# A change to a kernel

A Trainium2 kernel in raw Bass. Each change is traced through the code before it is run; then its result is given, and at the end why.

## The inputs

From the reference program:

~~~python
kernel_name = 'mk_flamingo_gated_d1_seqx_r8_348f5e'
~~~

The reference program's inputs, by name, type and shape:

~~~text
x: float32 [8, 128, 256]
ctx_2048: float32 [8, 128, 256]
g_xattn: float32 [1]
g_ffn: float32 [1]
L0_xattn_ssm_kernel: float32 [16, 256]
L0_xattn_D: float32 [16]
L0_ffn_router_w: float32 [256, 8]
L0_ffn_router_b: float32 [8]
L0_ffn_expert_w: float32 [8, 256, 256]
L0_ffn_expert_b: float32 [8, 256]
L0_ffn_out_w: float32 [256, 256]
L0_ffn_out_b: float32 [256]
~~~

## The kernel

This version passes the check below. Parts that the changes do not touch are left out, as marked.

~~~python
from contextlib import ExitStack
import concourse.bass as bass
from concourse import mybir
F32 = mybir.dt.float32
F32R = mybir.dt.float32r
U32 = mybir.dt.uint32
ALU = mybir.AluOpType
ACT = mybir.ActivationFunctionType
P = 128
HD = 8
HB = HD // 2
EPS = 1e-5
RING = 4
SLOTS = 8
RAW = 4
LOADS = 4
TOEP = ((0, 1), (1, 3), (4, 4), (8, 4), (12, 4))
BY_VECTOR = (0, 8, 13, 15, 18, 23, 24, 28, 30)
HALVED_BY_DVE, HALVED_BY_POOL = (1, 2, 3, 4, 5), (6, 7)
WARM_UP = (12, 1, 6, 1, 5, 5)
SUMS = (16, 18, 19, 21)
HALVES = (15, 15, 17)
ZTS = (27, 29, 30, 31)
ROUTER_SPLIT = 27
X_SCALES, X1_SCALES = 13, 27
ROUTER_REL = 15
WREL = (16, 18, 24, 29)
LATE_SUMS = (1, 2, 3, 4)
LATE_SPLIT = 5
LATE_ZTS = (10, 10, 12, 12)
LATE_ROUTE = 13
MIXED = (13, 15, 19, 21, 23, 25, 29)
PROJECTED = 5
def flamingo_kernel(nc, x, ctx_in, g_xattn, g_ffn, ssm_kernel, ssm_d, router_w, router_b, expert_w, expert_b,
                    out_w, out_b, out):
    B, S, L = x.shape
    H = ssm_kernel.shape[0]
    E = expert_w.shape[0]
    C = L // P
    G = 2
    BG = B // G
    CB = C * BG
    NP = HD * HD - HB * HB
    NPU = HB * HD
    BL = B // LOADS
    EP = E // 2
    assert S == P and H * HD == P and L == C * P and C == 2 and E * 4 * L * 4 <= 16 * 2048
    with ExitStack() as stack:
        def sb(name, shape, dt=F32):
            return stack.enter_context(nc.sbuf_tensor(name, shape, dt))
        def sem(name):
            return stack.enter_context(nc.semaphore(name))
# ... lines 53 to 59 left out
        zq_t = sb("zq_t", [P, G * CB * HD * P])
# ... lines 61 to 65 left out
        mix_t = sb("mix_t", [P, BG * L])
# ... lines 67 to 72 left out
        rw_t = sb("rw_t", [P, C * E])
        rwlast = sb("rwlast", [P, E])
        rw_hi = sb("rw_hi", [P, C * E], F32R)
        rw_lo = sb("rw_lo", [P, C * E], F32R)
        ident = sb("ident", [P, P])
        dcol = sb("dcol", [H, 1])
        gains = sb("gains", [P, 2])
        tgains = sb("tgains", [P, 2])
        halfg = sb("halfg", [P, 2])
        neghalf = sb("neghalf", [P, BG])
        stats = sb("stats", [P, BG * 6])
        mv = sb("mv", [P, BG * 2])
        negmean = sb("negmean", [P, 2 * B])
# ... lines 86 to 88 left out
        shift = sb("shift", [P, 2 * B])
        qscale = sb("qscale", [P, B])
# ... lines 91 to 101 left out
        scratch = nc.dram_tensor("kpad_dram", [H, L + P], F32, kind="Internal").ap()
        xv = x_t[:, :].rearrange("p (b l) -> p b l", b=B)
        cv = ctx_t[:, :].rearrange("p (b l) -> p b l", b=B)
        qv = q_t[:, :].rearrange("p (b l) -> p b l", b=B)
        ctxT = ctxT_t[:, :].rearrange("p (g c b n) -> p g c b n", g=G, c=C, b=BG)
        qT = qT_t[:, :].rearrange("p (g c b n) -> p g c b n", g=G, c=C, b=BG)
        ctxTm = ctxT_t[:, :].rearrange("p (g a n) -> p g a n", g=G, a=CB)
        qTm = qT_t[:, :].rearrange("p (g a n) -> p g a n", g=G, a=CB)
        kv = kv_t[:, :].rearrange("p (s a n) -> p s a n", s=SLOTS, a=CB)
        toep = toep_t[:, :].rearrange("p (h l) -> p h l", h=H)
        zq = zq_t[:, :].rearrange("p (g a i n) -> p g a i n", g=G, a=CB, i=HD)
        w_hi = w_hi_t[:, :].rearrange("p (c e n) -> p c e n", c=C, e=E)
        w_lo = w_lo_t[:, :].rearrange("p (c e n) -> p c e n", c=C, e=E)
        zT_hi = zT_hi_t[:, :].rearrange("p (b c n) -> p b c n", b=B, c=C)
        zT_lo = zT_lo_t[:, :].rearrange("p (b c n) -> p b c n", b=B, c=C)
        raw = ctx_t[:, :].rearrange("p (r c n) -> p r c n", r=RAW, c=C)
        wlast = wlast_t[:, :].rearrange("p (e n) -> p e n", e=E)
        mix = mix_t[:, :].rearrange("p (s n) -> p s n", s=BG)
        taps, kpad = mix_t[0:H, 0:L], mix_t[0:H, L:2 * L + P]
        mixT_hi = mixT_hi_t[:, :].rearrange("p (s n) -> p s n", s=2)
        mixT_lo = mixT_lo_t[:, :].rearrange("p (s n) -> p s n", s=2)
        ow_hi = ow_hi_t[:, :].rearrange("p (c n) -> p c n", c=C)
        ow_lo = ow_lo_t[:, :].rearrange("p (c n) -> p c n", c=C)
        ow = ow_t[:, :].rearrange("p (c n) -> p c n", c=C)
        last_mixT = zq_t[:, 0:C * P]
# ... lines 127 to 134 left out
        mvv = mv[:, :].rearrange("p (b k) -> p b k", k=2)
        ring = [stack.enter_context(nc.psum_tensor(f"ring{i}", [P, 512], F32)) for i in range(RING)]
        red = [stack.enter_context(nc.psum_tensor(f"red{i}", [P, 512], F32)) for i in range(2)]
        zbank = stack.enter_context(nc.psum_tensor("zbank", [P, 512], F32))
        obank = stack.enter_context(nc.psum_tensor("obank", [P, 512], F32))
        zbanks = (zbank, red[1])
        taps_in = sem("taps_in")
        scratch_written = sem("scratch_written")
        gains_in = sem("gains_in")
        context_in = [sem(f"context_in{i}") for i in range(LOADS)]
        x_in = [sem(f"x_in{i}") for i in range(LOADS)]
        toeplitz_in = [sem(f"toeplitz_in{i}") for i in range(len(TOEP))]
        router_in = sem("router_in")
        router_bias_in = sem("router_bias_in")
# ... lines 149 to 154 left out
        zeroed = sem("zeroed")
        constants_ready = sem("constants_ready")
        identity_ready = sem("identity_ready")
# ... lines 158 to 162 left out
        shifts_ready = sem("shifts_ready")
        router_relative = sem("router_relative")
        weights_relative = sem("weights_relative")
        weights_low_ready = sem("weights_low_ready")
        ones_ready = sem("ones_ready")
        bias_added = sem("bias_added")
        context_transposed = sem("context_transposed")
        queries_transposed = sem("queries_transposed")
        convolved = sem("convolved")
        summed = sem("summed")
        zT_ready = sem("zT_ready")
        logits_ready = sem("logits_ready")
        logit_rows_ready = sem("logit_rows_ready")
        experts_ready = sem("experts_ready")
        mixture_transposed = sem("mixture_transposed")
        projected = sem("projected")
        tanh_ready = sem("tanh_ready")
        context_evacuated = sem("context_evacuated")
        act_queries_evacuated = sem("act_queries_evacuated")
        means_ready = sem("means_ready")
        squares_ready = sem("squares_ready")
        late_queries_ready = sem("late_queries_ready")
        z_ready = sem("z_ready")
        z_high_ready = sem("z_high_ready")
        weights_high_ready = sem("weights_high_ready")
        out_weights_high_ready = sem("out_weights_high_ready")
        logits_evacuated = sem("logits_evacuated")
        logit_rows_evacuated = sem("logit_rows_evacuated")
        gap_tanh_ready = sem("gap_tanh_ready")
        gelu_ready = sem("gelu_ready")
        mixture_high_ready = sem("mixture_high_ready")
        taps_reversed = sem("taps_reversed")
        dve_products_ready = sem("dve_products_ready")
        dve_halved = sem("dve_halved")
        row_stats_ready = sem("row_stats_ready")
        moments_ready = sem("moments_ready")
        first_variances_ready = sem("first_variances_ready")
        first_query_scales_ready = sem("first_query_scales_ready")
        first_queries_ready = sem("first_queries_ready")
# ... lines 202 to 213 left out
        mixed_in = sem("mixed_in")
        out_weights_low_ready = sem("out_weights_low_ready")
        mixture_low_ready = sem("mixture_low_ready")
        y_ready = sem("y_ready")
        block = stack.enter_context(nc.Block())
        BLOCKS = [(b, k) for k in range(EP) for b in range(BG)] + [(b, k) for b in range(BG, B) for k in range(EP)]
        def due(schedule, n):
            return [i for i, at in enumerate(schedule) if at == n]
        def added(b, k):
            return 2 * BLOCKS.index((b, k)) + 2
        def rows(src, b0, n):
            return src[b0:b0 + n].rearrange("b s l -> s b l")
        def load(eng, dst, src, done, i):
            eng.dma_start(dst[:, BL * i:BL * (i + 1), :], rows(src, BL * i, BL)).then_inc(done[i], 16)
        def everywhere(src, offset, n):
            return bass.AP(src.tensor, offset, [[0, P], [1, n]])
        def backwards(tensor, width, offset):
            return bass.AP(tensor, offset + P - 1, [[width, P], [P, C], [-1, P]])
        def raw_weights(sp, e):
            if e >= RAW:
                sp.wait_ge(weights_high_ready, e - RAW + 1)
                sp.wait_ge(weights_low_ready, e - RAW + 1)
            sp.dma_start(raw[:, e % RAW], expert_w[e].rearrange("(c p) n -> p c n", c=C)).then_inc(weights_in[e], 16)
        def raw_bias(sp, e):
            sp.wait_ge(weights_in[e], 16)
            sp.dma_start(raw[P - 1:P, e % RAW, 1, :], expert_b[e:e + 1, :]).then_inc(bias_in[e], 16)
        @block.sync
        def _(sp):
            sp.dma_start(taps[:, :], ssm_kernel).then_inc(taps_in, 16)
            sp.dma_start(dcol[:, :], ssm_d.rearrange("(h a) -> h a", a=1)).then_inc(taps_in, 16)
            sp.wait_ge(taps_reversed, 1)
            sp.wait_ge(constants_ready, 1)
            sp.dma_start(scratch, kpad[:, :]).then_inc(scratch_written, 16)
            for i in range(2, LOADS):
                load(sp, cv, ctx_in, context_in, i)
            sp.wait_ge(scratch_written, 16)
            for i, (h, n) in enumerate(TOEP):
                src = bass.AP(scratch.tensor, h * (P + L), [[1, P], [P + L, n], [1, L]])
                sp.dma_start(toep[:, h:h + n, :], src).then_inc(toeplitz_in[i], 16)
            for i in range(2, LOADS):
                load(sp, xv, x, x_in, i)
            sp.dma_start(wlast, bass.AP(expert_w.tensor, (L - 1) * L,
                                        [[0, P], [L * L, E], [1, L]])).then_inc(last_rows_in, 16)
            sp.dma_start(rw, router_w.rearrange("(c p) n -> p c n", c=C)).then_inc(router_in, 16)
            sp.dma_start(rwlast[:, :], everywhere(router_w, (L - 1) * E, E)).then_inc(router_in, 16)
            sp.dma_start(obias[:, :], everywhere(out_b, 0, L)).then_inc(out_bias_in, 16)
            sp.dma_start(ow, out_w.rearrange("(c p) n -> p c n", c=C)).then_inc(out_weights_in, 16)
            sp.wait_ge(router_in, 32)
            sp.dma_start(rw_t[P - 1:P, E:2 * E], router_b.rearrange("(a n) -> a n", a=1)).then_inc(router_bias_in, 16)
            sp.wait_ge(context_transposed, B // BL)
            for e in range(RAW):
                raw_weights(sp, e)
            for e in range(RAW):
                raw_bias(sp, e)
            raw_weights(sp, RAW)
            for e in range(RAW + 1, E):
                raw_weights(sp, e)
                raw_bias(sp, e - 1)
            raw_bias(sp, E - 1)
            for b in range(B):
                sp.wait_ge(y_ready, b + 1)
                sp.dma_start(out[b], xv[:, b, :]).then_inc(results_out, 16)
            sp.wait_ge(results_out, 16 * B)
        def by_vector(n):
            return n in BY_VECTOR
        def products(eng, n, done):
            g, h = divmod(n, H)
            if n % H < 2:
                eng.wait_ge(context_evacuated, (g + 1) * (BG // BL))
            if n >= SLOTS:
                eng.wait_ge(convolved, n - SLOTS + 1)
            head = ctxTm[:, g, :, HD * h:HD * (h + 1)]
            lower = head[:, :, 0:HB]
            upper = head[:, :, HB:HD]
            dst = kv[:, n % SLOTS]
            eng.tensor_tensor(dst[:, :, 0:NPU].rearrange("p a (i j) -> p a i j", i=HB),
                              lower.unsqueeze(3).to_broadcast([P, CB, HB, HD]),
                              head.unsqueeze(2).to_broadcast([P, CB, HB, HD]), ALU.mult)
            eng.tensor_tensor(dst[:, :, NPU:NP].rearrange("p a (i j) -> p a i j", i=HB),
                              upper.unsqueeze(3).to_broadcast([P, CB, HB, HB]),
                              upper.unsqueeze(2).to_broadcast([P, CB, HB, HB]), ALU.mult).then_inc(done, 1)
        def halve_sum(eng, b, done):
            eng.wait_ge(read_out, (b // BG + 1) * H)
            terms = zq[:, b // BG, :, :, :].rearrange("p (c b) i n -> p c b (i n)", c=C)[:, :, b % BG, :]
            eng.tensor_tensor(terms[:, :, 0:HB * P], terms[:, :, 0:HB * P], terms[:, :, HB * P:HD * P],
                              ALU.add).then_inc(done, 1)
        @block.gpsimd
        def _(pool):
            def inverse_std(n):
                pool.tensor_tensor(rstd[:, BG * n:BG * (n + 1)], vareps[:, BG * n:BG * (n + 1)], neghalf[:, :],
                                   ALU.pow).then_inc(inverse_std_ready, 1)
            def scales(n):
                own = slice(BG * n, BG * (n + 1))
                pool.wait_ge(squares_ready, BG * n)
                pool.tensor_scalar(vareps[:, own], sumsq[:, own], 1.0 / L, EPS, ALU.mult,
                                   ALU.add).then_inc(variances_ready, 1)
                pool.wait_ge(variances_ready, n)
                inverse_std(n)
                pool.wait_ge(inverse_std_ready, n + 1)
                scale = rstd[:, own]
                if n == 1:
                    pool.wait_ge(tanh_ready, 1)
                    scale = qscale[:, own]
                    pool.tensor_scalar(scale, rstd[:, own], tgains[:, 0:1], None,
                                       ALU.mult).then_inc(late_query_scales_ready, 1)
                    pool.wait_ge(late_query_scales_ready, 1)
                pool.tensor_tensor(shift[:, own], negmean[:, own], scale, ALU.mult).then_inc(shifts_ready, 1)
            def relative(e):
                if e == 0:
                    pool.wait_ge(last_rows_in, 16)
                pool.wait_ge(bias_in[e], 16)
                r = e % RAW
                pool.tensor_tensor(raw[:, r, 0, :], raw[:, r, 0, :], wlast[:, e, :], ALU.subtract)
                pool.tensor_tensor(raw[0:P - 1, r, 1, :], raw[0:P - 1, r, 1, :], wlast[0:P - 1, e, :],
                                   ALU.subtract).then_inc(weights_relative, 1)
            def weights_low(e):
                pool.wait_ge(weights_high_ready, e + 1)
                pool.tensor_tensor(w_lo[:, :, e, :], raw[:, e % RAW], w_hi[:, :, e, :].bitcast(F32),
                                   ALU.subtract).then_inc(weights_low_ready, 1)
            pool.memset(kpad[:, L:L + P], 0.0).then_inc(constants_ready, 1)
            pool.memset(ident[:, :], 0.0).then_inc(zeroed, 1)
            pool.wait_ge(zeroed, 1)
            pool.affine_select(out=ident[:, :], in_=ident[:, :], compare_op=ALU.not_equal, fill=1.0, base=0,
                               pattern=[[-1, P]], channel_multiplier=1).then_inc(identity_ready, 1)
            pool.memset(neghalf[:, :], -0.5).then_inc(zeroed, 1)
            pool.iota(eids[:, :], pattern=[[1, E]], base=0, channel_multiplier=0,
                      allow_small_or_imprecise_dtypes=True).then_inc(constants_ready, 1)
            pool.wait_ge(zeroed, 2)
            for n in range(2 * H):
                if not by_vector(n):
                    products(pool, n, pool_products_ready)
                if n == 1:
                    pool.wait_ge(first_variances_ready, 1)
                    inverse_std(0)
                if n == X_SCALES:
                    scales(1)
                if n == ROUTER_REL:
                    pool.wait_ge(router_bias_in, 16)
                    pool.tensor_tensor(rw[:, 0], rw[:, 0], rwlast[:, :], ALU.subtract)
                    pool.tensor_tensor(rw[0:P - 1, 1], rw[0:P - 1, 1], rwlast[0:P - 1, :],
# ... lines 354 to 358 left out
                if n == ZTS[0] - 1:
                    pool.wait_ge(queries_transposed, LOADS)
                    pool.memset(qv[:, :, L - 1:L], 1.0).then_inc(ones_ready, 1)
                if n == X1_SCALES:
# ... lines 363 to 375 left out
            for b in range(B):
                if b == 0:
                    pool.wait_ge(gain_terms_ready, 3)
                pool.wait_ge(z_ready, b + 1)
                pool.tensor_tensor(xv[:, b, :], xv[:, b, :], obias[:, :], ALU.add).then_inc(bias_added, 1)
        @block.scalar
        def _(act):
            act.preload_act_table(ACT.Gelu_apprx_tanh)
            for i in range(2):
                load(act, cv, ctx_in, context_in, i)
            for i in range(2):
                load(act, xv, x, x_in, i)
            act.dma_start(gains[:, 0:1], everywhere(g_xattn, 0, 1)).then_inc(gains_in, 16)
            act.dma_start(gains[:, 1:2], everywhere(g_ffn, 0, 1)).then_inc(gains_in, 16)
            def evacuate(dst, banks, ready, done, i):
                act.wait_ge(ready, i + 1)
                g, k = divmod(i, BG // BL)
                act.activation(dst[:, g, :, BL * k:BL * (k + 1), :].rearrange("p c b n -> p c (b n)"),
                               banks[i % 2][:, :].rearrange("p (c n) -> p c n", c=C), ACT.Copy).then_inc(done, 1)
            def statistics(n):
                b, calls = n % B, n - BG
                if n >= B:
                    act.wait_ge(x1_ready, b + 1)
                elif b % BL == 0:
                    act.wait_ge(x_in[b // BL], 16)
                act.activation(junk[:, 0:L], xv[:, b, :], ACT.Identity, scale=-1.0 / L,
                               accum_out=negmean[:, n:n + 1]).then_inc(means_ready, 1)
                act.wait_ge(means_ready, calls + 1)
                if calls:
                    act.wait_ge(squares_ready, calls)
                act.activation(junk[:, L:2 * L], xv[:, b, :], ACT.Square, bias=negmean[:, n:n + 1],
                               accum_out=sumsq[:, n:n + 1]).then_inc(squares_ready, 1)
            def queries(i):
                act.wait_ge(shifts_ready, 1)
                for b in range(BL * i, BL * (i + 1)):
                    act.activation(backwards(q_t, B * L, b * L), xv[:, b, :].rearrange("p (c n) -> p c n", c=C),
                                   ACT.Identity, scale=qscale[:, b:b + 1],
                                   bias=shift[:, b:b + 1]).then_inc(late_queries_ready, 1)
            def split_weights(e):
                act.wait_ge(weights_relative, e + 1)
                act.activation(w_hi[:, :, e, :], raw[:, e % RAW], ACT.Copy).then_inc(weights_high_ready, 1)
            def projection_high():
                act.wait_ge(out_weights_in, 16)
                act.activation(ow_hi_t[:, :], ow_t[:, :], ACT.Copy).then_inc(out_weights_high_ready, 1)
            def normalise(b):
                if b % BG == 0:
                    act.wait_ge(shifts_ready, 2 + b // BG)
                    act.wait_ge(ones_ready, 1)
                act.activation(qv[:, b, 0:L - 1], xv[:, b, 0:L - 1], ACT.Identity, scale=rstd[:, B + b:B + b + 1],
                               bias=shift[:, B + b:B + b + 1]).then_inc(z_ready, 1)
            def z_high(b):
                act.wait_ge(zT_ready, b + 1)
                act.activation(zT_hi[:, b].rearrange("p c n -> p (c n)"), zbanks[b % 2][:, 0:L],
                               ACT.Copy).then_inc(z_high_ready, 1)
            def route(g):
                act.wait_ge(logits_ready, g + 1)
                act.activation(lgT_sb[:, :], red[0][0:E, :], ACT.Copy).then_inc(logits_evacuated, 1)
            def route_columns(g):
                act.wait_ge(logit_rows_ready, g + 1)
                if g:
                    act.wait_ge(gates_ready, g)
                act.activation(lg[:, :], red[1][:, 0:BG * E], ACT.Copy).then_inc(logit_rows_evacuated, 1)
            def route_gap(g):
                act.wait_ge(gap_ready, g + 1)
                act.activation(tgap[:, :], gap[:, :], ACT.Tanh, scale=0.5).then_inc(gap_tanh_ready, 1)
            def activate(n):
                for e, m in ((0, 1), (1, 1)) if n == len(BLOCKS) - 1 else ((0, 2),):
                    act.wait_ge(experts_ready, n + e + 1)
                    y = ring[(n + e) % RING][:, 0:L * m]
                    act.activation(y, y, ACT.Gelu_apprx_tanh).then_inc(gelu_ready, 1)
            def mixed(b):
                act.wait_ge(mixture_transposed, b + 1)
                if b >= 2:
                    act.wait_ge(projected, b - 1)
                act.activation(mixT_hi[:, b % 2], obank[:, 0:C * P], ACT.Copy).then_inc(mixture_high_ready, 1)
            for i in range(2):
                evacuate(ctxT, red, context_transposed, context_evacuated, i)
            act.wait_ge(gains_in, 32)
            act.activation(tgains[:, :], gains[:, :], ACT.Tanh).then_inc(tanh_ready, 1)
            for i in range(2, LOADS):
                evacuate(ctxT, red, context_transposed, context_evacuated, i)
            evacuate(qT, (zbank, obank), queries_transposed, act_queries_evacuated, 0)
            for b in range(BG, B):
                statistics(b)
            for i in range(2, LOADS):
                queries(i)
            for i in range(2, LOADS):
                evacuate(qT, (zbank, obank), queries_transposed, act_queries_evacuated, i)
# ... lines 464 to 510 left out
            act.wait_ge(mixture_transposed, B)
            act.activation(last_mixT[:, 0:P], obank[:, 0:P], ACT.Copy).then_inc(mixture_high_ready, 1)
        @block.tensor
        def _(pe):
            pe.wait_ge(identity_ready, 1)
            def warm_up(n, bank):
                for _ in range(n):
                    pe.transpose(bank[:, 0:P], ident[:, :], ident[:, :])
            def transposed(src, banks, produced, i):
                for c in range(C):
                    for b in range(BL):
                        last = pe.transpose(banks[i % 2][:, P * (BL * c + b):P * (BL * c + b + 1)],
                                            src[:, BL * i + b, P * c:P * (c + 1)], ident[:, :])
                last.then_inc(produced, 1)
            def context(i):
                pe.wait_ge(context_in[i], 16)
                if i >= 2:
                    pe.wait_ge(context_evacuated, i - 1)
                transposed(cv, red, context_transposed, i)
            def queries(i):
                if i < 2:
                    pe.wait_ge(first_queries_ready, BL * (i + 1))
                else:
                    pe.wait_ge(late_queries_ready, BL * (i - 1))
                if i == 2:
                    pe.wait_ge(act_queries_evacuated, 1)
                if i == 3:
                    pe.wait_ge(dve_queries_evacuated, 1)
                transposed(qv, (zbank, obank), queries_transposed, i)
            def ring_free(n):
                last = n - RING
                if last >= 2 * H:
                    pe.wait_ge(mixed_in, 2 * (last - 2 * H + 1))
                elif last >= 0:
                    pe.wait_ge(read_out, last + 1)
            def convolve(n):
                g, h = divmod(n, H)
                for i, (first, _) in enumerate(TOEP):
                    if n == first:
                        pe.wait_ge(toeplitz_in[i], 16)
                if by_vector(n):
                    pe.wait_ge(dve_products_ready, BY_VECTOR.index(n) + 1)
                else:
                    pe.wait_ge(pool_products_ready, n + 1 - sum(by_vector(m) for m in range(n)))
                ring_free(n)
                half = BG * NP
                y = ring[n % RING]
                src = kv[:, n % SLOTS].rearrange("p (c b) n -> p c (b n)", c=C)
                within, before = toep[:, h, P:2 * P], toep[:, h, 0:P]
                pe.matmul(y[:, 0:half], within, src[:, 0], start=True, stop=True)
                pe.matmul(y[:, half:2 * half], before, src[:, 0], start=True, stop=False)
                pe.matmul(y[:, half:2 * half], within, src[:, 1], start=False, stop=True).then_inc(convolved, 1)
            def sum_channels(b):
                g = b // BG
# ... lines 565 to 584 left out
            def z_transposed(b):
                pe.wait_ge(z_ready, b + 1)
                if b >= 2:
                    pe.wait_ge(z_low_ready, b - 1)
                for c in range(C):
                    last = pe.transpose(zbanks[b % 2][:, P * c:P * (c + 1)], qv[:, b, P * c:P * (c + 1)], ident[:, :])
                last.then_inc(zT_ready, 1)
            def route_logits(g):
                pe.wait_ge(router_split_ready, 2)
                pe.wait_ge(z_low_ready, BG * (g + 1))
                pe.wait_ge(x1_ready, BG * (g + 1))
                own = slice(BG * g, BG * (g + 1))
                for c in range(C):
                    for n, (w, z) in enumerate(((rw_hi, zT_hi), (rw_hi, zT_lo), (rw_lo, zT_hi))):
                        last = pe.matmul(red[0][0:E, :], w[:, E * c:E * (c + 1)], z[:, own, c, :],
                                         start=(c == 0 and n == 0), stop=(c == C - 1 and n == 2))
                last.then_inc(logits_ready, 1)
            def route_rows(g):
                pe.wait_ge(logits_evacuated, g + 1)
                for b in range(BG):
                    last = pe.transpose(red[1][:, E * b:E * (b + 1)], lgT_sb[:, P * b:P * (b + 1)], ident[0:E, 0:E])
                last.then_inc(logit_rows_ready, 1)
# ... lines 607 to 624 left out
            def mix_transposed(b):
                pe.wait_ge(mixed_in, added(b, EP - 1))
                if b:
                    pe.wait_ge(mixture_low_ready, b)
                else:
                    pe.wait_ge(act_queries_evacuated, LOADS - 1)
                for c in range(C):
                    last = pe.transpose(obank[:, P * c:P * (c + 1)], mix[:, b % BG, P * c:P * (c + 1)], ident[:, :])
                last.then_inc(mixture_transposed, 1)
            def last_mixture():
                pe.wait_ge(mixture_low_ready, B - 1)
                for c in range(C):
                    pe.wait_ge(mixed_in, 2 * len(BLOCKS) + c)
                    pe.transpose((obank, red[1])[c][:, 0:P], mix[:, (B - 1) % BG, P * c:P * (c + 1)],
                                 ident[:, :]).then_inc(mixture_transposed, 1)
                pe.wait_ge(y_ready, B - 1)
                pe.wait_ge(mixture_high_ready, B)
                pe.matmul(zbank[:, 0:L], last_mixT[:, 0:P], ow[:, 0, :], start=True, stop=False)
                pe.wait_ge(mixture_low_ready, B)
                pe.matmul(zbank[:, 0:L], last_mixT[:, P:2 * P], ow[:, 1, :], start=False,
                          stop=True).then_inc(projected, 1)
            def project(b):
                if b == 0:
                    pe.wait_ge(out_weights_low_ready, 1)
                if b:
                    pe.wait_ge(y_ready, b)
                pe.wait_ge(mixture_low_ready, b + 1)
                for c in range(C):
                    hi, lo = mixT_hi[:, b % 2, P * c:P * (c + 1)], mixT_lo[:, b % 2, P * c:P * (c + 1)]
                    pe.matmul(zbank[:, 0:L], hi, ow_hi[:, c, :], start=(c == 0), stop=False)
                    pe.matmul(zbank[:, 0:L], hi, ow_lo[:, c, :], start=False, stop=False)
                    last = pe.matmul(zbank[:, 0:L], lo, ow_hi[:, c, :], start=False, stop=(c == C - 1))
                last.then_inc(projected, 1)
            warm_up(WARM_UP[0], ring[RING - 1])
            for i in range(LOADS):
                context(i)
                warm_up(WARM_UP[i + 1], ring[RING - 1])
            for n in range(2 * H):
                convolve(n)
                if n == 0:
                    queries(0)
                    queries(1)
                if n == 14:
                    queries(2)
                if n == 15:
                    queries(3)
                for i in due(SUMS, n):
                    sum_channels(i)
# ... lines 673 to 696 left out
        def _(dve):
            def statistics(b):
                dve.bn_stats(stats[:, 6 * b:6 * (b + 1)], xv[:, b, :]).then_inc(row_stats_ready, 1)
                dve.wait_ge(row_stats_ready, b + 1)
                dve.bn_aggr(mvv[:, b, :], stats[:, 6 * b:6 * (b + 1)]).then_inc(moments_ready, 1)
            def query_scales():
                dve.wait_ge(inverse_std_ready, 1)
                dve.wait_ge(tanh_ready, 1)
                dve.tensor_scalar(qscale[:, 0:BG], rstd[:, 0:BG], tgains[:, 0:1], None,
                                  ALU.mult).then_inc(first_query_scales_ready, 1)
            def evacuate_queries():
                dve.wait_ge(queries_transposed, 2)
                dve.tensor_copy(qT[:, 0, :, BL:BG, :].rearrange("p c b n -> p c (b n)"),
                                obank[:, :].rearrange("p (c n) -> p c n", c=C)).then_inc(dve_queries_evacuated, 1)
            def queries(i):
                dve.wait_ge(first_query_scales_ready, 1)
                for b in range(BL * i, BL * (i + 1)):
                    dve.tensor_scalar(backwards(q_t, B * L, b * L), xv[:, b, :].rearrange("p (c n) -> p c n", c=C),
                                      mvv[:, b, 0:1], qscale[:, b:b + 1], ALU.subtract,
                                      ALU.mult).then_inc(first_queries_ready, 1)
            def query_products(n):
                g, h = divmod(n, H)
                if h == 0:
                    dve.wait_ge(act_queries_evacuated, 2 * g + 1)
                    dve.wait_ge(dve_queries_evacuated, 1)
                dve.wait_ge(convolved, n + 1)
                y = ring[n % RING][:, 0:CB * NP].rearrange("p (a n) -> p a n", a=CB)
                rows_lo = y[:, :, 0:NPU].rearrange("p a (i j) -> p a i j", i=HB)
                rows_hi = y[:, :, NPU:NP].rearrange("p a (i j) -> p a i j", i=HB)
                q = qTm[:, g, :, HD * h:HD * (h + 1)]
                dst = zq[:, g, :, :, HD * h:HD * (h + 1)]
                dve.tensor_tensor(dst[:, :, 0:HB, :], rows_lo, q[:, :, 0:HB].unsqueeze(3).to_broadcast([P, CB, HB, HD]),
                                  ALU.mult)
                q_hi = q[:, :, HB:HD].unsqueeze(3).to_broadcast([P, CB, HB, HB])
                dve.tensor_tensor(dst[:, :, HB:HD, HB:HD], rows_hi, q_hi, ALU.mult)
                dve.tensor_tensor(dst[:, :, HB:HD, 0:HB], rows_lo[:, :, :, HB:HD].rearrange("p a i j -> p a j i"), q_hi,
                                  ALU.mult).then_inc(read_out, 1)
            def residual(b):
                dve.wait_ge(summed, b + 1)
                row = xv[:, b, :].rearrange("p (c n) -> p c n", c=C)
                dve.tensor_tensor(row, backwards(red[b % 2], 512, 0), row, ALU.add).then_inc(x1_ready, 1)
            def z_low(b):
                dve.wait_ge(z_high_ready, b + 1)
                dve.tensor_tensor(zT_lo[:, b].rearrange("p c n -> p (c n)"), zbanks[b % 2][:, 0:L],
                                  zT_hi[:, b].rearrange("p c n -> p (c n)").bitcast(F32),
                                  ALU.subtract).then_inc(z_low_ready, 1)
            def projection_low():
                dve.wait_ge(out_weights_high_ready, 1)
                dve.tensor_tensor(ow_lo_t[:, :], ow_t[:, :], ow_hi_t[:, :].bitcast(F32),
                                  ALU.subtract).then_inc(out_weights_low_ready, 1)
            def mix_low(b):
                dve.wait_ge(mixture_high_ready, b + 1)
                dve.tensor_tensor(mixT_lo[:, b % 2], obank[:, 0:C * P], mixT_hi[:, b % 2].bitcast(F32),
                                  ALU.subtract).then_inc(mixture_low_ready, 1)
            def router_split():
                dve.wait_ge(router_relative, 1)
                dve.tensor_copy(rw_hi[:, :], rw_t[:, :]).then_inc(router_split_ready, 1)
                dve.wait_ge(router_split_ready, 1)
                dve.tensor_tensor(rw_lo[:, :], rw_t[:, :], rw_hi[:, :].bitcast(F32),
                                  ALU.subtract).then_inc(router_split_ready, 1)
# ... lines 757 to 790 left out
            def accumulate(n, b, k):
# ... lines 792 to 797 left out
                for e in range(2):
                    gate = gates[:, b, 2 * k + e:2 * k + e + 1]
                    if n == len(BLOCKS) - 1 and e == 1:
                        dve.wait_ge(gelu_ready, n + 2)
                        dve.wait_ge(mixed_in, 2 * n + 1)
                        for c in range(C):
                            half = acc[:, P * c:P * (c + 1)]
                            dve.scalar_tensor_tensor(out=half, in0=ring[(n + 1) % RING][:, P * c:P * (c + 1)],
                                                     scalar=gate, in1=half, op0=ALU.mult, op1=ALU.add).then_inc(mixed_in, 1)
                    elif k == 0 and e == 0:
                        dve.tensor_scalar(acc, ring[n % RING][:, 0:L], gate, None, ALU.mult).then_inc(mixed_in, 1)
                    else:
                        dve.wait_ge(mixed_in, 2 * n + 1 if e else added(b, k - 1))
                        dve.scalar_tensor_tensor(out=acc, in0=ring[n % RING][:, L * e:L * (e + 1)], scalar=gate,
                                                 in1=acc, op0=ALU.mult, op1=ALU.add).then_inc(mixed_in, 1)
            def finish(b):
                dve.wait_ge(projected, b + 1)
                dve.wait_ge(bias_added, b + 1)
                dve.tensor_tensor(xv[:, b, :], zbank[:, 0:L], xv[:, b, :], ALU.add).then_inc(y_ready, 1)
            dve.wait_ge(taps_in, 32)
            dve.tensor_copy(kpad[:, 0:L - 1], bass.AP(mix_t, L - 1, [[BG * L, H], [-1, L - 1]]))
            dve.tensor_tensor(kpad[:, L - 1:L], taps[:, 0:1], dcol[:, :], ALU.add).then_inc(taps_reversed, 1)
            for b in range(BG):
                if b % BL == 0:
                    dve.wait_ge(x_in[b // BL], 16)
                statistics(b)
            dve.wait_ge(moments_ready, BG)
            dve.tensor_scalar(vareps[:, 0:BG], mvv[:, :, 1], EPS, None, ALU.add).then_inc(first_variances_ready, 1)
            products(dve, 0, dve_products_ready)
            query_scales()
            queries(0)
            queries(1)
            evacuate_queries()
            for n in range(2 * H):
                if by_vector(n + 3):
                    products(dve, n + 3, dve_products_ready)
                query_products(n)
                for i in due(HALVES, n):
# ... lines 836 to 844 left out
            projection_low()
            dve.tensor_scalar(halfg[:, 0:1], tgains[:, 1:2], 0.5, None, ALU.mult).then_inc(gain_terms_ready, 1)
            dve.tensor_scalar(halfg[:, 1:2], tgains[:, 1:2], -0.5, None, ALU.mult).then_inc(gain_terms_ready, 1)
            dve.wait_ge(out_bias_in, 16)
            dve.tensor_scalar(obias[:, :], obias[:, :], tgains[:, 1:2], None, ALU.mult).then_inc(gain_terms_ready, 1)
            residual(BG)
            choose(0)
# ... lines 852 to 870 left out
_INS = ["x", "ctx_2048", "g_xattn", "g_ffn", "L0_xattn_ssm_kernel", "L0_xattn_D", "L0_ffn_router_w", "L0_ffn_router_b",
        "L0_ffn_expert_w", "L0_ffn_expert_b", "L0_ffn_out_w", "L0_ffn_out_b"]
def kernel(**inputs):
# ... lines 874 to 879 left out
    for name in _INS:
        a = _np.ascontiguousarray(inputs[name])
        arrays[f"in_{name}"] = a
        args.append(nc.dram_tensor(f"in_{name}", a.shape, _mybir.dt.from_np(a.dtype), kind="ExternalInput").ap())
    shape = inputs["x"].shape
    args.append(nc.dram_tensor("out_0", shape, _mybir.dt.float32, kind="ExternalOutput").ap())
# ... lines 886 to 889 left out
~~~

## The check

Each version is built for the chip and then run in the instruction-level simulator with its race detector on. The run must end, and the outputs must be finite and agree with the reference within bounds. A version can fail by a data race, a semaphore race, a deadlock, NaN or inf, wrong values, a read of memory that it has not written, or a refusal by the build. The simulator fills memory that was never written with NaN and refuses most reads of bytes that still belong to an earlier tile.

## Change 1, to the kernel above

~~~diff
--- before.py
+++ after.py
@@ -14,8 +14,11 @@
 SLOTS = 8
 RAW = 4
 LOADS = 4
-TOEP = ((0, 1), (1, 3), (4, 4), (8, 4), (12, 4))
-BY_VECTOR = (0, 8, 13, 15, 18, 23, 24, 28, 30)
+HEADS = (1, 2, 3, 0, 4, 5, 6, 7, 8, 9, 10, 11, 12, 13, 14, 15)
+DIRECT = 3
+LATE_CONTEXT = (3, 4)
+TOEP = ((0, 1), (4, 4), (8, 4), (12, 4))
+BY_VECTOR = (2, 8, 13, 15, 18, 23, 24, 28, 30)
 HALVED_BY_DVE, HALVED_BY_POOL = (1, 2, 3, 4, 5), (6, 7)
 WARM_UP = (12, 1, 6, 1, 5, 5)
 SUMS = (16, 18, 19, 21)
@@ -76,6 +79,7 @@
         rw_lo = sb("rw_lo", [P, C * E], F32R)
         ident = sb("ident", [P, P])
         dcol = sb("dcol", [H, 1])
+        drow = sb("drow", [P, H])
         gains = sb("gains", [P, 2])
         tgains = sb("tgains", [P, 2])
         halfg = sb("halfg", [P, 2])
@@ -109,6 +113,7 @@
         qTm = qT_t[:, :].rearrange("p (g a n) -> p g a n", g=G, a=CB)
         kv = kv_t[:, :].rearrange("p (s a n) -> p s a n", s=SLOTS, a=CB)
         toep = toep_t[:, :].rearrange("p (h l) -> p h l", h=H)
+        hankel = zq_t[:, 0:DIRECT * L].rearrange("p (h l) -> p h l", h=DIRECT)
         zq = zq_t[:, :].rearrange("p (g a i n) -> p g a i n", g=G, a=CB, i=HD)
         w_hi = w_hi_t[:, :].rearrange("p (c e n) -> p c e n", c=C, e=E)
         w_lo = w_lo_t[:, :].rearrange("p (c e n) -> p c e n", c=C, e=E)
@@ -117,6 +122,7 @@
         raw = ctx_t[:, :].rearrange("p (r c n) -> p r c n", r=RAW, c=C)
         wlast = wlast_t[:, :].rearrange("p (e n) -> p e n", e=E)
         mix = mix_t[:, :].rearrange("p (s n) -> p s n", s=BG)
+        antident = mix_t[:, 3 * L:3 * L + P]
         taps, kpad = mix_t[0:H, 0:L], mix_t[0:H, L:2 * L + P]
         mixT_hi = mixT_hi_t[:, :].rearrange("p (s n) -> p s n", s=2)
         mixT_lo = mixT_lo_t[:, :].rearrange("p (s n) -> p s n", s=2)
@@ -139,6 +145,8 @@
         obank = stack.enter_context(nc.psum_tensor("obank", [P, 512], F32))
         zbanks = (zbank, red[1])
         taps_in = sem("taps_in")
+        hankel_in = sem("hankel_in")
+        skips_in = sem("skips_in")
         scratch_written = sem("scratch_written")
         gains_in = sem("gains_in")
         context_in = [sem(f"context_in{i}") for i in range(LOADS)]
@@ -166,7 +174,9 @@
         weights_low_ready = sem("weights_low_ready")
         ones_ready = sem("ones_ready")
         bias_added = sem("bias_added")
+        hankel_causal = sem("hankel_causal")
         context_transposed = sem("context_transposed")
+        flipped = sem("flipped")
         queries_transposed = sem("queries_transposed")
         convolved = sem("convolved")
         summed = sem("summed")
@@ -177,6 +187,7 @@
         mixture_transposed = sem("mixture_transposed")
         projected = sem("projected")
         tanh_ready = sem("tanh_ready")
+        before_ready = sem("before_ready")
         context_evacuated = sem("context_evacuated")
         act_queries_evacuated = sem("act_queries_evacuated")
         means_ready = sem("means_ready")
@@ -192,6 +203,8 @@
         gelu_ready = sem("gelu_ready")
         mixture_high_ready = sem("mixture_high_ready")
         taps_reversed = sem("taps_reversed")
+        within_ready = sem("within_ready")
+        first_shifts_ready = sem("first_shifts_ready")
         dve_products_ready = sem("dve_products_ready")
         dve_halved = sem("dve_halved")
         row_stats_ready = sem("row_stats_ready")
@@ -217,6 +230,8 @@
         y_ready = sem("y_ready")
         block = stack.enter_context(nc.Block())
         BLOCKS = [(b, k) for k in range(EP) for b in range(BG)] + [(b, k) for b in range(BG, B) for k in range(EP)]
+        def item(n):
+            return n // H, HEADS[n % H]
         def due(schedule, n):
             return [i for i, at in enumerate(schedule) if at == n]
         def added(b, k):
@@ -227,6 +242,8 @@
             eng.dma_start(dst[:, BL * i:BL * (i + 1), :], rows(src, BL * i, BL)).then_inc(done[i], 16)
         def everywhere(src, offset, n):
             return bass.AP(src.tensor, offset, [[0, P], [1, n]])
+        def flipped_heads(part, i, n):
+            return bass.AP((zbank, obank)[part], P * i + P - 1, [[512, P], [P, n], [-1, P]])
         def backwards(tensor, width, offset):
             return bass.AP(tensor, offset + P - 1, [[width, P], [P, C], [-1, P]])
         def raw_weights(sp, e):
@@ -241,6 +258,12 @@
         def _(sp):
             sp.dma_start(taps[:, :], ssm_kernel).then_inc(taps_in, 16)
             sp.dma_start(dcol[:, :], ssm_d.rearrange("(h a) -> h a", a=1)).then_inc(taps_in, 16)
+            for i in range(1, 2):
+                load(sp, xv, x, x_in, i)
+            sp.dma_start(hankel, bass.AP(ssm_kernel.tensor, HEADS[0] * L - (P - 1),
+                                         [[1, P], [L, DIRECT], [1, L]])).then_inc(hankel_in, 16)
+            sp.dma_start(gains[:, 0:1], everywhere(g_xattn, 0, 1)).then_inc(gains_in, 16)
+            sp.dma_start(gains[:, 1:2], everywhere(g_ffn, 0, 1)).then_inc(gains_in, 16)
             sp.wait_ge(taps_reversed, 1)
             sp.wait_ge(constants_ready, 1)
             sp.dma_start(scratch, kpad[:, :]).then_inc(scratch_written, 16)
@@ -277,8 +300,8 @@
         def by_vector(n):
             return n in BY_VECTOR
         def products(eng, n, done):
-            g, h = divmod(n, H)
-            if n % H < 2:
+            g, h = item(n)
+            if n % H < DIRECT:
                 eng.wait_ge(context_evacuated, (g + 1) * (BG // BL))
             if n >= SLOTS:
                 eng.wait_ge(convolved, n - SLOTS + 1)
@@ -335,16 +358,22 @@
             pool.wait_ge(zeroed, 1)
             pool.affine_select(out=ident[:, :], in_=ident[:, :], compare_op=ALU.not_equal, fill=1.0, base=0,
                                pattern=[[-1, P]], channel_multiplier=1).then_inc(identity_ready, 1)
+            pool.memset(antident, 0.0).then_inc(zeroed, 1)
             pool.memset(neghalf[:, :], -0.5).then_inc(zeroed, 1)
+            pool.wait_ge(zeroed, 2)
+            pool.affine_select(out=antident, in_=antident, compare_op=ALU.not_equal, fill=1.0, base=1 - P,
+                               pattern=[[1, P]], channel_multiplier=1).then_inc(identity_ready, 1)
             pool.iota(eids[:, :], pattern=[[1, E]], base=0, channel_multiplier=0,
                       allow_small_or_imprecise_dtypes=True).then_inc(constants_ready, 1)
-            pool.wait_ge(zeroed, 2)
+            pool.wait_ge(zeroed, 3)
+            pool.wait_ge(hankel_in, 16)
+            pool.affine_select(out=hankel[:, :, 0:P], in_=hankel[:, :, 0:P], compare_op=ALU.is_ge, fill=0.0, base=1 - P,
+                               pattern=[[0, DIRECT], [1, P]], channel_multiplier=1).then_inc(hankel_causal, 1)
+            pool.wait_ge(first_variances_ready, 1)
+            inverse_std(0)
             for n in range(2 * H):
                 if not by_vector(n):
                     products(pool, n, pool_products_ready)
-                if n == 1:
-                    pool.wait_ge(first_variances_ready, 1)
-                    inverse_std(0)
                 if n == X_SCALES:
                     scales(1)
                 if n == ROUTER_REL:
@@ -381,12 +410,11 @@
         @block.scalar
         def _(act):
             act.preload_act_table(ACT.Gelu_apprx_tanh)
+            for i in range(1):
+                load(act, xv, x, x_in, i)
             for i in range(2):
                 load(act, cv, ctx_in, context_in, i)
-            for i in range(2):
-                load(act, xv, x, x_in, i)
-            act.dma_start(gains[:, 0:1], everywhere(g_xattn, 0, 1)).then_inc(gains_in, 16)
-            act.dma_start(gains[:, 1:2], everywhere(g_ffn, 0, 1)).then_inc(gains_in, 16)
+            act.dma_start(drow[:, :], everywhere(ssm_d, 0, H)).then_inc(skips_in, 16)
             def evacuate(dst, banks, ready, done, i):
                 act.wait_ge(ready, i + 1)
                 g, k = divmod(i, BG // BL)
@@ -405,8 +433,15 @@
                     act.wait_ge(squares_ready, calls)
                 act.activation(junk[:, L:2 * L], xv[:, b, :], ACT.Square, bias=negmean[:, n:n + 1],
                                accum_out=sumsq[:, n:n + 1]).then_inc(squares_ready, 1)
+            def before():
+                act.wait_ge(flipped, 2)
+                act.activation(toep[:, HEADS[0]:HEADS[0] + DIRECT, 0:P], flipped_heads(1, 0, DIRECT),
+                               ACT.Copy).then_inc(before_ready, 1)
             def queries(i):
-                act.wait_ge(shifts_ready, 1)
+                if i < 2:
+                    act.wait_ge(first_shifts_ready, 1)
+                else:
+                    act.wait_ge(shifts_ready, 1)
                 for b in range(BL * i, BL * (i + 1)):
                     act.activation(backwards(q_t, B * L, b * L), xv[:, b, :].rearrange("p (c n) -> p c n", c=C),
                                    ACT.Identity, scale=qscale[:, b:b + 1],
@@ -448,13 +483,15 @@
                 if b >= 2:
                     act.wait_ge(projected, b - 1)
                 act.activation(mixT_hi[:, b % 2], obank[:, 0:C * P], ACT.Copy).then_inc(mixture_high_ready, 1)
+            act.wait_ge(gains_in, 32)
+            act.activation(tgains[:, :], gains[:, :], ACT.Tanh).then_inc(tanh_ready, 1)
             for i in range(2):
                 evacuate(ctxT, red, context_transposed, context_evacuated, i)
-            act.wait_ge(gains_in, 32)
-            act.activation(tgains[:, :], gains[:, :], ACT.Tanh).then_inc(tanh_ready, 1)
+            before()
+            queries(1)
+            evacuate(qT, (zbank, obank), queries_transposed, act_queries_evacuated, 0)
             for i in range(2, LOADS):
                 evacuate(ctxT, red, context_transposed, context_evacuated, i)
-            evacuate(qT, (zbank, obank), queries_transposed, act_queries_evacuated, 0)
             for b in range(BG, B):
                 statistics(b)
             for i in range(2, LOADS):
@@ -528,15 +565,22 @@
                     pe.wait_ge(context_evacuated, i - 1)
                 transposed(cv, red, context_transposed, i)
             def queries(i):
-                if i < 2:
-                    pe.wait_ge(first_queries_ready, BL * (i + 1))
+                if i == 0:
+                    pe.wait_ge(within_ready, DIRECT)
+                    pe.wait_ge(before_ready, 1)
+                    pe.wait_ge(first_queries_ready, BL)
                 else:
-                    pe.wait_ge(late_queries_ready, BL * (i - 1))
+                    pe.wait_ge(late_queries_ready, BL * i)
                 if i == 2:
                     pe.wait_ge(act_queries_evacuated, 1)
                 if i == 3:
                     pe.wait_ge(dve_queries_evacuated, 1)
                 transposed(qv, (zbank, obank), queries_transposed, i)
+            def flip(part):
+                for i in range(DIRECT):
+                    last = pe.matmul((zbank, obank)[part][:, P * i:P * (i + 1)], antident,
+                                     hankel[:, i, P * part:P * (part + 1)], start=True, stop=True)
+                last.then_inc(flipped, 1)
             def ring_free(n):
                 last = n - RING
                 if last >= 2 * H:
@@ -544,9 +588,12 @@
                 elif last >= 0:
                     pe.wait_ge(read_out, last + 1)
             def convolve(n):
-                g, h = divmod(n, H)
+                g, h = item(n)
+                if n < DIRECT:
+                    pe.wait_ge(before_ready, 1)
+                    pe.wait_ge(within_ready, n + 1)
                 for i, (first, _) in enumerate(TOEP):
-                    if n == first:
+                    if n < H and h == first:
                         pe.wait_ge(toeplitz_in[i], 16)
                 if by_vector(n):
                     pe.wait_ge(dve_products_ready, BY_VECTOR.index(n) + 1)
@@ -656,14 +703,20 @@
                     last = pe.matmul(zbank[:, 0:L], lo, ow_hi[:, c, :], start=False, stop=(c == C - 1))
                 last.then_inc(projected, 1)
             warm_up(WARM_UP[0], ring[RING - 1])
-            for i in range(LOADS):
+            for i in range(2):
                 context(i)
                 warm_up(WARM_UP[i + 1], ring[RING - 1])
+            pe.wait_ge(identity_ready, 2)
+            pe.wait_ge(hankel_causal, 1)
+            for part in range(2):
+                flip(part)
+            warm_up(WARM_UP[3], ring[RING - 1])
+            queries(0)
+            queries(1)
             for n in range(2 * H):
                 convolve(n)
-                if n == 0:
-                    queries(0)
-                    queries(1)
+                for i in due(LATE_CONTEXT, n):
+                    context(2 + i)
                 if n == 14:
                     queries(2)
                 if n == 15:
@@ -704,6 +757,9 @@
                 dve.wait_ge(tanh_ready, 1)
                 dve.tensor_scalar(qscale[:, 0:BG], rstd[:, 0:BG], tgains[:, 0:1], None,
                                   ALU.mult).then_inc(first_query_scales_ready, 1)
+                dve.wait_ge(first_query_scales_ready, 1)
+                dve.scalar_tensor_tensor(out=shift[:, 0:BG], in0=mvv[:, :, 0], scalar=-1.0, in1=qscale[:, 0:BG],
+                                         op0=ALU.mult, op1=ALU.mult).then_inc(first_shifts_ready, 1)
             def evacuate_queries():
                 dve.wait_ge(queries_transposed, 2)
                 dve.tensor_copy(qT[:, 0, :, BL:BG, :].rearrange("p c b n -> p c (b n)"),
@@ -715,8 +771,8 @@
                                       mvv[:, b, 0:1], qscale[:, b:b + 1], ALU.subtract,
                                       ALU.mult).then_inc(first_queries_ready, 1)
             def query_products(n):
-                g, h = divmod(n, H)
-                if h == 0:
+                g, h = item(n)
+                if n % H == 0:
                     dve.wait_ge(act_queries_evacuated, 2 * g + 1)
                     dve.wait_ge(dve_queries_evacuated, 1)
                 dve.wait_ge(convolved, n + 1)
@@ -823,10 +879,14 @@
                 statistics(b)
             dve.wait_ge(moments_ready, BG)
             dve.tensor_scalar(vareps[:, 0:BG], mvv[:, :, 1], EPS, None, ALU.add).then_inc(first_variances_ready, 1)
-            products(dve, 0, dve_products_ready)
+            dve.wait_ge(skips_in, 16)
+            dve.wait_ge(flipped, 1)
+            for i, h in enumerate(HEADS[0:DIRECT]):
+                dve.scalar_tensor_tensor(out=toep[:, h, P:2 * P], in0=antident, scalar=drow[:, h:h + 1],
+                                         in1=flipped_heads(0, i, 1), op0=ALU.mult, op1=ALU.add).then_inc(within_ready, 1)
             query_scales()
             queries(0)
-            queries(1)
+            products(dve, BY_VECTOR[0], dve_products_ready)
             evacuate_queries()
             for n in range(2 * H):
                 if by_vector(n + 3):
~~~

### Trace

1. The diff in its order.
- Constants: `HEADS`, `DIRECT = 3`, `LATE_CONTEXT = (3, 4)`; `TOEP` loses heads 1 to 3; `BY_VECTOR` starts with 2 instead of 0.
- Buffers: `drow` [P, 16]; `hankel` is `zq_t` columns 0:768; `antident` is `mix_t` columns 768:896.
- Six semaphores, with waits and increments.
- SP: x load 1, `hankel`, gains moved or added. ACT: x load 0 first, `drow`, earlier tanh, `before()`, `queries(1)`.
- Pool: `antident`, causal mask on `hankel`, earlier `inverse_std(0)`.
- PE: `flip` into `zbank`/`obank`, earlier `queries(0)` and `queries(1)`, later contexts 2 and 3, head order by `item`.
- DVE: the within blocks, `first_shifts_ready`, product 2 in place of 0.

2. Sizes. `pe.transpose` fills `P * (BL * c + b + 1)` columns of a 512-column bank with C = 2, so BL = 2, B = 8, BG = 4, CB = 8. `mix_t` has 1024 columns: taps 0:256, kpad 256:640, `antident` 768:896. No overlap. `drow` adds 64 bytes per partition, small growth.

3. Are the directly built Toeplitz values right? Before: `kpad[j] = taps[255-j]` with the skip added at j = 255, so `toep[p,h,l] = k[255-p-l]`, zero for negative indices. Now the DMA has offset 1·256 − 127 = 129, so `hankel[p,i,l] = k[h, l+p-127]`, with h = 1 + i. The largest address is 129 + 127 + 512 + 255 = 1023, inside 4096. The mask keeps `1 - P + p + l >= 0` on l < 128. Head 1's underrun reads head 0's tail and is masked away. For l in 128:256 the index runs 1 to 255, needing no mask.

4. The flip. `pe.matmul(..., antident, hankel...)` computes lhsT.T @ rhs; `antident` is 1 at p + m = 127, so row m receives hankel row 127 − m: `k[n-m]` for part 0, `k[128+n-m]` for part 1. `flipped_heads` then reads column 127 − m: `k[127-p-m]` for within and `k[255-p-m]` for before. Both equal the old values. The skip is `antident * drow[:, h]`, landing at p + m = 127, where the old +D lay. Values agree.

5. Who orders `zq_t`? SP writes `hankel` and increments `hankel_in`; Pool waits 16, masks, increments `hankel_causal`; PE waits 1. The first `zq` write is `query_products(0)` after `dve.wait_ge(convolved, 1)`. That matmul follows both flips in PE order, and the Trainium skill's tensor engine page states that matmuls complete in program order. The alias closes.

6. Can `pool.wait_ge(zeroed, 2)` be met by the `neghalf` memset before `antident` is zeroed? Both increments are on Pool. Per the Trainium skill's GPSIMD page, each core finishes its share of N before N+1, and completion needs all eight cores, so the later memset cannot complete first. The wait value 2 therefore covers `antident`. The wait for 3 covers `neghalf` before `inverse_std(0)`. `identity_ready` 1 and 2 follow the same order.

7. Banks. Flip part 0 writes `zbank` 0:384, part 1 `obank`. DVE waits `flipped >= 1` and reads only `zbank`, while PE writes `obank`; ACT waits 2 and reads `obank`. `queries(0)` rewrites `zbank` after `within_ready` 3, and `before_ready` 1, waited there too, covers `queries(1)` into `obank`. Each flip matmul starts and stops its own columns, so clearing bits costs nothing. `antident` reaches DVE through PE's `identity_ready` 2 and `flipped`.

8. Is the startup a cycle? SP's DMAs up to gains have no waits. ACT takes tanh, then ctx 0 and 1, which PE transposes without evacuation waits. PE flips after Pool's mask. DVE gives `first_variances_ready` before waiting on `flipped`, so Pool's `inverse_std(0)` proceeds. DVE then has `inverse_std_ready` 1 and `tanh_ready` 1, producing qscale and shift. ACT `before()` precedes `queries(1)`, which needs `first_shifts_ready`, given by DVE without any need of ACT beyond tanh. PE `queries(0)` needs within 3, before 1, first queries 2; `queries(1)` needs late queries 2. DVE product 2 needs `context_evacuated` 2, and `evacuate_queries` needs `queries_transposed` 2. Every edge points backward.

9. Late query counts. ACT's `queries(1)`, `(2)`, `(3)` raise `late_queries_ready` to 2, 4, 6; PE waits `BL * i` = 2, 4, 6. `first_queries_ready` reaches 2 and PE waits 2. `shifts_ready` still gets its first increment only from `scales(1)`, since DVE has its own semaphore. DVE waits `first_query_scales_ready` before reading qscale for shift. ACT's read of x rows 2 and 3 is ordered through DVE's wait on `x_in[1]`.

10. Late contexts. `context(2)` after convolve 3 waits `context_evacuated` 1 and writes `red[0]`; `context(3)` after convolve 4 waits 2 and writes `red[1]`. Might `sum_channels` at n = 16 overwrite them before ACT reads? `convolve(16)` waits Pool's product 16, and `n % H < DIRECT` makes that product wait for 4 evacuations. DVE's product 18 has 18 % 16 = 2, so it waits 4 too. `sum_channels` is partly left out, but this order precedes its call.

11. Product counts. Pool makes 0, 1, 3, 4...; convolve 3 waits 4 − 1 = 3. DVE's product 2 is its first and convolve 2 waits `index + 1` = 1. In the loop `by_vector(n + 3)` first hits at n = 5 for 8: `convolved >= 1`, already met. Product 30 at n = 27 waits 23, also met.

12. Head order. n = 3 is head 0 and waits `toeplitz_in[0]`; n = 4, 8, 12 wait the others; n = 0 to 2 wait the direct semaphores. `products`, `convolve`, `query_products` all use `item(n)`, and slots and rings still go by n. In group 1 PE has passed all these waits. ACT, DVE and DMA write disjoint pieces of `toep`.

13. Operand legality. The within `scalar_tensor_tensor` has one PSUM tensor (`in1`), an SBUF tensor and an SBUF scalar, legal for VectorE. Its `in1` pattern is [128, 1, 128] against [128, 128] for `out` and `in0`: element counts agree, and the size-1 dimension adds no address. Whether the builder insists on equal rank is not printed. `route_logits` already mixes a two-dimensional output with a three-dimensional operand, though in a matmul. This stays the residual doubt. The reversed PSUM read has the form `residual` uses.

14. Removed waits. DVE's `queries(1)` moved to ACT with its own wait; Pool's mid-loop wait moved before the loop; gains increments still total 32. ACT's x load 1 moved to SP with the same semaphore.

15. Weighing: values, counts, banks and the startup chain all close. The riskiest new access is `hankel` inside `zq_t`, closed by `dve.wait_ge(convolved, n + 1)`. What remains is the rank of one operand and the unprinted lines. The forecast is a pass.

Verdict before the run: it passes the check (chance of passing: 77 in 100).

### Result

The version passed the check. It also gave the right result on a Trainium2 chip.

## Why change 1 passed

A near version failed with a data race:

~~~text
PsumBankConflict: PSUM bank conflict (core 0): Activation READ(zbank) and the earlier DVE READ(zbank) both use PSUM bank 6, partitions 0-31, and nothing orders them: the earlier instruction is DVE instruction #4 and engine Activation is only synchronized with DVE instructions through #0.
[cut]
~~~

From that version to this one (the hunks that bear on the fault; 9 others are left out):

~~~diff
--- before.py
+++ after.py
@@ -242,7 +243,6 @@
         def everywhere(src, offset, n):
             return bass.AP(src.tensor, offset, [[0, P], [1, n]])
-        def flipped_head(i, part):
-            at = i % 2 * L + (1 - part) * P
-            return bass.AP((zbank, obank)[i // 2], at + P - 1, [[512, P], [-1, P]])
+        def flipped_heads(part, i, n):
+            return bass.AP((zbank, obank)[part], P * i + P - 1, [[512, P], [P, n], [-1, P]])
         def backwards(tensor, width, offset):
             return bass.AP(tensor, offset + P - 1, [[width, P], [P, C], [-1, P]])
@@ -433,9 +434,13 @@
                 act.activation(junk[:, L:2 * L], xv[:, b, :], ACT.Square, bias=negmean[:, n:n + 1],
                                accum_out=sumsq[:, n:n + 1]).then_inc(squares_ready, 1)
-            def before(i):
-                act.wait_ge(flipped, DIRECT)
-                act.activation(toep[:, HEADS[i], 0:P], flipped_head(i, 0), ACT.Copy).then_inc(before_ready, 1)
+            def before():
+                act.wait_ge(flipped, 2)
+                act.activation(toep[:, HEADS[0]:HEADS[0] + DIRECT, 0:P], flipped_heads(1, 0, DIRECT),
+                               ACT.Copy).then_inc(before_ready, 1)
             def queries(i):
-                act.wait_ge(shifts_ready, 1)
+                if i < 2:
+                    act.wait_ge(first_shifts_ready, 1)
+                else:
+                    act.wait_ge(shifts_ready, 1)
                 for b in range(BL * i, BL * (i + 1)):
                     act.activation(backwards(q_t, B * L, b * L), xv[:, b, :].rearrange("p (c n) -> p c n", c=C),
@@ -561,8 +566,10 @@
                 transposed(cv, red, context_transposed, i)
             def queries(i):
-                if i < 2:
-                    pe.wait_ge(first_queries_ready, BL * (i + 1))
+                if i == 0:
+                    pe.wait_ge(within_ready, DIRECT)
+                    pe.wait_ge(before_ready, 1)
+                    pe.wait_ge(first_queries_ready, BL)
                 else:
-                    pe.wait_ge(late_queries_ready, BL * (i - 1))
+                    pe.wait_ge(late_queries_ready, BL * i)
                 if i == 2:
                     pe.wait_ge(act_queries_evacuated, 1)
@@ -570,7 +577,9 @@
                     pe.wait_ge(dve_queries_evacuated, 1)
                 transposed(qv, (zbank, obank), queries_transposed, i)
-            def flip(i):
-                pe.matmul((zbank, obank)[i // 2][:, i % 2 * L:(i % 2 + 1) * L], antident, hankel[:, i, :], start=True,
-                          stop=True).then_inc(flipped, 1)
+            def flip(part):
+                for i in range(DIRECT):
+                    last = pe.matmul((zbank, obank)[part][:, P * i:P * (i + 1)], antident,
+                                     hankel[:, i, P * part:P * (part + 1)], start=True, stop=True)
+                last.then_inc(flipped, 1)
             def ring_free(n):
                 last = n - RING
@@ -861,9 +874,4 @@
             dve.tensor_copy(kpad[:, 0:L - 1], bass.AP(mix_t, L - 1, [[BG * L, H], [-1, L - 1]]))
             dve.tensor_tensor(kpad[:, L - 1:L], taps[:, 0:1], dcol[:, :], ALU.add).then_inc(taps_reversed, 1)
-            dve.wait_ge(skips_in, 16)
-            dve.wait_ge(flipped, DIRECT)
-            for i in range(DIRECT):
-                dve.scalar_tensor_tensor(out=toep[:, HEADS[i], P:2 * P], in0=antident, scalar=drow[:, HEADS[i]:HEADS[i] + 1],
-                                         in1=flipped_head(i, 1), op0=ALU.mult, op1=ALU.add).then_inc(within_ready, 1)
             for b in range(BG):
                 if b % BL == 0:
@@ -872,8 +880,12 @@
             dve.wait_ge(moments_ready, BG)
             dve.tensor_scalar(vareps[:, 0:BG], mvv[:, :, 1], EPS, None, ALU.add).then_inc(first_variances_ready, 1)
-            products(dve, 0, dve_products_ready)
+            dve.wait_ge(skips_in, 16)
+            dve.wait_ge(flipped, 1)
+            for i, h in enumerate(HEADS[0:DIRECT]):
+                dve.scalar_tensor_tensor(out=toep[:, h, P:2 * P], in0=antident, scalar=drow[:, h:h + 1],
+                                         in1=flipped_heads(0, i, 1), op0=ALU.mult, op1=ALU.add).then_inc(within_ready, 1)
             query_scales()
             queries(0)
-            queries(1)
+            products(dve, BY_VECTOR[0], dve_products_ready)
             evacuate_queries()
             for n in range(2 * H):
~~~

The place most likely to break was the sharing of `zbank` and `obank` by DVE and ACT while the direct Toeplitz blocks are built.

In the near version `flip(i)` wrote both halves of head i into `(zbank, obank)[i // 2]`, so heads 0 and 1 of the flip lay in `zbank` together. After `flipped` reached `DIRECT`, ACT's `before(i)` copied one half while DVE's `scalar_tensor_tensor` read the other. Both waited on PE's `flipped`, DVE on the `skips_in` DMA as well, and nothing ordered one read against the other. The message names this: an Activation read and an earlier DVE read of `zbank`, bank 6.

The passing version sorts by half. `flip(part)` writes `(zbank, obank)[part]`. DVE reads `flipped_heads(0, i, 1)` from `zbank`, and ACT reads `flipped_heads(1, 0, DIRECT)` from `obank`. When the engines change banks for the queries, PE's `queries(0)` first waits `within_ready` `DIRECT` and `before_ready` 1.

The rule is in the message and in the Trainium skill's PSUM page: two engines on one bank and quadrant at once collide, reads against reads included. That page measured the collision on chips; the near version has no chip run here. The passing version was also right on a chip.

The trace in hindsight. Step 7 decided it: it gave each engine its own bank during the flip and found the `within_ready` and `before_ready` waits that precede the banks' reuse.

Step 1 is false in a count: "Six semaphores". The diff adds seven: `hankel_in`, `skips_in`, `hankel_causal`, `flipped`, `before_ready`, `within_ready` and `first_shifts_ready`. Nothing later depends on it.

Step 8 says too much with "without any need of ACT beyond tanh": DVE's chain also waits `x_in[0]` and `skips_in`, and `flipped` follows the context loads 0 and 1, all of them DMAs that ACT issues. ACT issues them before its first wait, so the conclusion that there is no cycle stands.

The other counts hold when redone, such as 1023 as the largest `hankel` address and 2, 4, 6 for `late_queries_ready`.

The pass settles step 13's doubt about the size-1 dimension of `flipped_heads(0, i, 1)`. Step 10 touched the left-out `sum_channels` but rested on the printed wait of product 16. Step 15 ranked the `hankel` alias as riskiest, whereas the near run broke at the shared bank of step 7.

To carry over. When two engines drain PSUM results after the same matmul semaphore, check that each reads its own bank (or quadrant), since two unordered reads of one bank also collide; then check that the producer waits for both before it refills the banks.
